# A change to a kernel

A Trainium2 kernel in raw Bass. Each change is traced through the code before it is run; then its result is given, and at the end why.

## The inputs

From the reference program:

~~~python
kernel_name = 'mk_gnn_ffn_d1_gnn_r8_90c850'
~~~

The reference program's inputs, by name, type and shape:

~~~text
x: float32 [1250, 768]
src: int32 [40000]
dst: int32 [40000]
L0_gnn_W1: float32 [768, 768]
L0_gnn_att_src1: float32 [768]
L0_gnn_att_dst1: float32 [768]
L0_gnn_b1: float32 [768]
L0_gnn_W2: float32 [768, 768]
L0_gnn_att_src2: float32 [768]
L0_gnn_att_dst2: float32 [768]
L0_gnn_b2: float32 [768]
L0_ffn_Wqk: float32 [768, 1536]
L0_ffn_bqk: float32 [1536]
L0_ffn_Wv: float32 [3, 768, 256]
L0_ffn_bv: float32 [3, 256]
L0_ffn_conv_w: float32 [256, 1, 3]
L0_ffn_conv_b: float32 [256]
L0_ffn_glob: float32 [4, 256]
L0_ffn_pos_bias: float32 [64, 64]
L0_ffn_Wg1: float32 [768, 32]
L0_ffn_bg1: float32 [32]
L0_ffn_Wg2: float32 [32, 3]
L0_ffn_bg2: float32 [3]
L0_ffn_Wp: float32 [768, 768]
L0_ffn_bp: float32 [768]
~~~

## The kernel

This version passes the check below. Parts that the changes do not touch are left out, as marked.

~~~python
import numpy as np
import concourse.bass as bass
from concourse import mybir
from contextlib import ExitStack
F32 = mybir.dt.float32
F32R = mybir.dt.float32r
BF16 = mybir.dt.bfloat16
FP16 = mybir.dt.float16
I32 = mybir.dt.int32
U16 = mybir.dt.uint16
BYTES = {F32: 4, F32R: 4, I32: 4, BF16: 2, FP16: 2, U16: 2}
ALU = mybir.AluOpType
# ... lines 13 to 16 left out
D = 768
# ... lines 18 to 20 left out
T = 125
NT = N // T
P = 128
KC = D // P
HALF = D // 2
HC = HD // P
G = 80
GE = E // G
ET = GE // T
# ... lines 30 to 33 left out
PER_TILE = G // NT
# ... lines 35 to 37 left out
WX = D + 2
LN_EPS = 1e-5
NEG_SLOPE = 0.2
# ... lines 41 to 47 left out
SCALE = HD ** -0.5
# ... lines 49 to 51 left out
class Own:
    def __init__(self, eng, sem):
        self.eng, self.sem, self.base, self.n = eng, sem, 0, 0
    def mark(self, ins):
        ins.then_inc(self.sem, 1)
        self.n += 1
    def wait(self):
        self.eng.wait_ge(self.sem, self.base + self.n)
    def done(self, ins):
        self.mark(ins)
        self.wait()
    def enter(self, i, steps):
        kept = (self.base, self.n, steps)
        self.base, self.n = self.base + self.n + i * steps, 0
        return kept
    def leave(self, kept, times):
        base, n, steps = kept
        assert self.n == steps, (self.n, steps)
        self.base, self.n = base, n + times * steps
def program(nc, x, src, dst, gnn, ffn, out):
    ctx = ExitStack()
    with ctx:
        def sem(name):
            return ctx.enter_context(nc.semaphore(name))
        BASE, TOP = 16512, 229368
        tensors = {}
        def sb(name, shape, dt, offset):
            size = int(np.prod(shape[1:])) * BYTES[dt]
            assert offset % 4 == 0 and BASE + offset + size <= TOP, (name, offset, size)
            tensors[name] = (offset, size)
            return nc.alloc_sbuf_tensor_at(name, shape, dt, offset=BASE + offset)
        def after(name):
            o, s = tensors[name]
            return (o + s + 31) // 32 * 32
        ident = sb("ident", [P, P], F32, 0)
        ones = sb("ones", [P, P], F32, after("ident"))
        gate_scale = sb("gate_scale", [T, HEADS, NT], F32, after("ones"))
        asd = sb("asd", [T, NT, 2], F32, after("gate_scale"))
        small = sb("small", [P, 64], F32, after("asd"))
        flag = sb("flag", [1, 1], I32, after("small"))
# ... lines 92 to 94 left out
        Wg = [sb("W_hi", [P, KC, WX], F32R, after("counts")), None]
        Wg[1] = sb("W_lo", [P, KC, WX], F32R, after("W_hi"))
        XT = [sb("XT_hi", [P, KC, T], F32R, after("W_lo")), None]
        XT[1] = sb("XT_lo", [P, KC, T], F32R, after("XT_hi"))
        Wraw = sb("Wraw", [P, KC, WX], F32, tensors["counts"][0])
        xall = sb("xall", [T, NT, D], F32, after("XT_lo"))
# ... lines 101 to 108 stand in the diff
        shift = sb("shift", [T, NT], F32, after("varep"))
        minus_half = sb("minus_half", [T, NT], F32, after("shift"))
        oh_src = sb("oh_src", [T, RING, ET, OHS], BF16, after("minus_half"))
        oh_win = sb("oh_win", [T, RING, ET, NT * W], BF16, after("oh_src"))
# ... lines 113 to 118 stand in the diff
        tab_high = sb("tab_high", [T, ET, G], F32, after("tab_dst"))
        e0 = tensors["H_hi"][0]
        dst_i = sb("dst_i", [G, GE], I32, e0)
        src_i = sb("src_i", [G, GE], I32, e0 + 4096)
        dst_f = sb("dst_f", [G, GE], F32, e0 + 2 * 4096)
        src_high = sb("src_high", [G, GE], F32, e0 + 3 * 4096)
        src_low = sb("src_low", [G, GE], F32, e0 + 4 * 4096)
        rel = sb("rel", [G, GE], F32, e0 + 5 * 4096)
        win = sb("win", [G, GE], F32, e0 + 6 * 4096)
        iota_i = sb("iota_i", [T, NT * W], I32, e0 + 7 * 4096)
        attb = sb("attb", [P, 2, D], F32, e0 + 8 * 4096)
        junk_w = sb("junk_w", [P, D], F32, e0 + 10 * 4096)
        tab_rel = sb("tab_rel", [T, ET, G], F32, tensors["xn"][0])
        tab_ok = sb("tab_ok", [T, ET, G], F32, after("tab_rel"))
        tab_to = sb("tab_to", [T, ET, G], F32, tensors["xt_raw"][0])
        ct_f = sb("ct_f", [T, 2, NT, T], F32, tensors["oh_src"][0])
# ... lines 135 to 140 stand in the diff
        far = sb("far", [T, N], BF16, after("prob"))
        junk = sb("junk", [T, N], BF16, after("far"))
        PT = [sb("PT_hi", [T, NT, T], F32R, after("junk")), None]
        PT[1] = sb("PT_lo", [T, NT, T], F32R, after("PT_hi"))
        rows = sb("rows", [T, D], F32, after("PT_lo"))
# ... lines 146 to 150 left out
        xnT = [sb("xnT_hi", [P, KC, N], F32R, tensors["W_hi"][0]), None]
# ... lines 152 to 158 left out
        assert after("half2") <= tensors["asb"][0]
        qT = [sb("qT_hi", [P, HC, N], F32R, tensors["H_hi"][0]), None]
# ... lines 161 to 181 left out
        assert after("ys_out") <= tensors["xnT_hi"][0]
# ... lines 183 to 193 left out
        assert after("pexp") <= tensors["w_raw"][0] and after("w_raw") <= tensors["asb"][0]
        y_in = sb("y_in", [T, NT, D], F32, tensors["xnT_hi"][0])
        x2_in = sb("x2_in", [T, NT - 1, D], F32, after("y_in"))
        assert after("x2_in") <= tensors["pexp"][0]
        yT = [sb("yT_hi", [P, 2, KC, T], F32R, tensors["qT_hi"][0]), None]
# ... lines 199 to 201 left out
        assert after("x2_last") <= tensors["v_hi"][0]
        bp_b = sb("bp_b", [T, D], F32, tensors["q_raw"][0])
# ... lines 204 to 206 left out
        def bank(b, rows, cols):
            return PS[0:rows, b, 0:cols]
        edges_in, bases_in, x_in, w_in, att_in = (sem(s) for s in
            ("edges_in", "bases_in", "x_in", "w_in", "att_in"))
        dve_counts = sem("dve_counts")
# ... lines 212 to 220 stand in the diff
        h_done, h_hi_ready, h_lo_ready = (sem(s) for s in
# ... lines 222 to 233 stand in the diff
        LAYER = [{name: sem(f"{name}_{l}") for name in (
            "bias_in", "diag_ready", "asb_turned", "asb_ready", "line_ready", "arg_ready", "exp_ready",
            "probs_ready", "probs_turned", "pt_hi", "pt_lo", "rows_done", "rows_out", "rows_turned",
            "xt_hi", "xt_lo", "msgs_done", "msgs_out")} for l in range(2)]
        ws_in, ws_hi, ws_lo, tabs_in, tri_ready = (sem(s) for s in ("ws_in", "ws_hi", "ws_lo", "tabs_in", "tri_ready"))
        group_done, group_hi, group_free, conv_ready, conv_hi = (sem(s) for s in
            ("group_done", "group_hi", "group_free", "conv_ready", "conv_hi"))
        scores_done, max_ready, pexp_ready, pexp_turned, pexp_hi, pexp_lo = (sem(s) for s in
            ("scores_done", "max_ready", "pexp_ready", "pexp_turned", "pexp_hi", "pexp_lo"))
        gate_arg, gate_exp, gate_ready = (sem(s) for s in ("gate_arg", "gate_exp", "gate_ready"))
        ys_stored = [sem("ys_stored_even"), sem("ys_stored_odd")]
        y_loaded = [sem(f"y_loaded_{n}") for n in range(len(Y_LOADS))]
        x2_loaded = [sem("x2_loaded"), sem("x2_last_loaded")]
        out_stored = [sem("out_stored_even"), sem("out_stored_odd")]
        bp_in, y_scaled, y_turned, yt_hi, yt_lo, x2_plus, proj_done, out_ready = (sem(s) for s in
# ... lines 249 to 252 left out
        def rows_in(eng, to, frm, s):
            eng.dma_start(to[0:120], frm[0:120]).then_inc(s, 16)
            eng.dma_start(to[120:T], frm[120:T]).then_inc(s, 16)
# ... lines 256 to 258 left out
        def act_line(l, d):
            L = LAYER[l]
            if not isinstance(d, int) or d >= 1:
                nc.scalar.wait_ge(L["probs_turned"], d)
            nc.scalar.activation(prob[:, :], asb[:, :, :].rearrange("p a b -> p (a b)"), ACT.Identity,
                                 bias=ad_slope[:, bass.ds(d, 1)], scale=NEG_SLOPE).then_inc(L["line_ready"], 1)
            nc.scalar.wait_ge(L["arg_ready"], d + 1)
            nc.scalar.activation(prob[:, :], prob[:, :], ACT.Exp).then_inc(L["exp_ready"], 1)
        def act_probs_high(l, d):
            L = LAYER[l]
            nc.scalar.wait_ge(L["probs_turned"], d + 1)
            nc.scalar.activation(PT[0][:, :, :], blocks(0, NT)[0:T, :, 0:T], ACT.Copy).then_inc(L["pt_hi"], 1)
        def act_rows_high(l, d):
# ... lines 272 to 275 left out
            else:
                nc.scalar.wait_ge(L["rows_turned"], d + 1)
                nc.scalar.activation(xnT[0][:, :, bass.ds(d * T, T)], blocks(row_bank(l, d), KC)[:, :, 0:T], ACT.Copy).then_inc(L["xt_hi"], 1)
        def act_normalise(d):
            nc.scalar.wait_ge(ln_ready, d + 1)
            nc.scalar.activation(xn2[:, :], rows[:, :], ACT.Identity, bias=ln2[:, 3:4], scale=ln2[:, 2:3]).then_inc(xn2_ready, 1)
        def act_messages_next(l, d):
            L = LAYER[l]
            if l == 0:
                nc.scalar.wait_ge(L["msgs_done"], d + 1)
                to = h_next[:, bass.ds(d, 1), :].rearrange("p a d -> p (a d)")
                nc.scalar.activation(to[:, 0:HALF], bank(5, T, HALF), ACT.Copy)
                nc.scalar.activation(to[:, HALF:D], bank(6, T, HALF), ACT.Copy)
                nc.scalar.activation(asd[:, bass.ds(d, 1), :].rearrange("p a b -> p (a b)"), PS[0:T, 6, HALF:HALF + 2], ACT.Copy).then_inc(L["msgs_out"], 1)
        def act_attention(l):
# ... lines 291 to 295 left out
            act.activation(asb[:, :, :], blocks(0, NT)[0:T, :, 0:T], ACT.Copy).then_inc(L["asb_ready"], 1)
# ... lines 297 to 302 left out
            if l == 0:
                act_rows_high(l, 0)
                with act.Fori(1, NT - 2) as d:
# ... lines 306 to 314 left out
            else:
                act_normalise(0)
                act_weight(0)
                with act.Fori(1, NT - 2) as d:
# ... lines 319 to 326 left out
        def dve_probs(l, d, own, stats_of=None):
            L, dve = LAYER[l], nc.vector
            cnt = counts[:, bass.ds(d, 1), :].rearrange("p a b -> p (a b)")
            ad = asd[:, bass.ds(d, 1), 1:2].rearrange("p a b -> p (a b)")
# ... lines 331 to 338 left out
            dve.tensor_scalar(prob[:, :], prob[:, :], stat[:, 2:3], 0.0, ALU.subtract, ALU.min).then_inc(L["arg_ready"], 1)
# ... lines 340 to 342 left out
            dve.scalar_tensor_tensor(prob[:, :], prob[:, :], 1.0, cnt, ALU.mult, ALU.mult, accum_out=stat[:, 3:4]).then_inc(L["probs_ready"], 1)
            dve.wait_ge(L["probs_ready"], d + 1)
            own.done(dve.reciprocal(rden[:, bass.ds(d, 1)], stat[:, 3:4]))
        PROB_STEPS = 7
        def dve_probs_low(l, d):
            L, dve = LAYER[l], nc.vector
            dve.wait_ge(L["pt_hi"], d + 1)
            dve.tensor_tensor(PT[1][:, :, :], blocks(0, NT)[0:T, :, 0:T], PT[0][:, :, :].bitcast(F32), ALU.subtract).then_inc(L["pt_lo"], 1)
        def dve_rows_out(l, d):
# ... lines 352 to 358 left out
            for h in range(2):
                part = slice(h * HALF, (h + 1) * HALF)
                dve.wait_ge(L["rows_done"], 2 * d + 1 + h)
                dve.scalar_tensor_tensor(rows[:, part], bank(3 + h, T, HALF), rden[:, bass.ds(d, 1)], other[:, part], ALU.mult, ALU.add).then_inc(L["rows_out"], 1)
        def dve_row_stats(d, own):
# ... lines 364 to 371 left out
            dve.tensor_scalar(ln2[:, 1:2], mv2[:, 1:2], LN_EPS, None, ALU.add).then_inc(var_ready, 1)
        STAT_STEPS = 3
        def dve_rows_low(l, d):
# ... lines 375 to 377 left out
            if l == 0:
                dve.scalar_tensor_tensor(XT[1][:, :, :], src, 0.0, XT[0][:, :, :].bitcast(F32), ALU.max, ALU.subtract).then_inc(L["xt_lo"], 1)
            else:
                at = bass.ds(d * T, T)
                dve.tensor_tensor(xnT[1][:, :, at], src, xnT[0][:, :, at].bitcast(F32), ALU.subtract).then_inc(L["xt_lo"], 1)
        def dve_attention(l, own):
# ... lines 384 to 390 left out
            dve.tensor_tensor(diag[:, :, :], ident[0:T, 0:T].rearrange("p (o a) -> p o a", o=1).to_broadcast([T, NT, T]),
                              asd[:, :, 0:1].to_broadcast([T, NT, T]), ALU.mult).then_inc(L["diag_ready"], 1)
# ... lines 393 to 397 left out
            if l == 0:
# ... lines 399 to 402 left out
                with dve.Fori(1, NT - 2) as d:
                    kept = own.enter(d - 1, PROB_STEPS)
# ... lines 405 to 414 left out
            else:
# ... lines 416 to 418 left out
                with dve.Fori(1, NT - 2) as d:
                    kept = own.enter(d - 1, PROB_STEPS + STAT_STEPS)
# ... lines 421 to 434 left out
        def pe_attention(l):
# ... lines 436 to 472 left out
            def next_messages(d):
                if l == 1:
                    return
                pe.wait_ge(w2_lo, 1)
# ... lines 477 to 610 left out
        def act_weight(b):
# ... lines 612 to 616 left out
            nc.scalar.activation(Ws[0][b % 3][:, :, 0:width], w_raw[:, :, 0:width], ACT.Copy).then_inc(ws_hi, 1)
        def act_columns(kind, e):
            to = (qT if kind == "q" else kT)[0]
            for n in range(HC * 3):
# ... lines 621 to 623 left out
                nc.scalar.activation(to[:, c, start:start + size], bank(6 + u % 2, P, size), ACT.Identity, bias=bias_col(kind, e, c)).then_inc(group_hi, 1)
        def act_values(e, i):
            u = USE["v", e, i]
            nc.scalar.wait_ge(group_done, u + 1)
            nc.scalar.activation(vs[0][:, i, :], bank(6 + u % 2, T, HD), ACT.Copy).then_inc(group_hi, 1)
        def act_exp(e, i):
            nc.scalar.wait_ge(max_ready, e * NT + i + 1)
            r = i % 2
            nc.scalar.activation(pexp[0:T, 0:seen(i)], PS[0:T, 0:3, :].rearrange("p b c -> p (b c)")[:, 0:seen(i)], ACT.Exp,
                                 bias=att_max[:, 2 + r:3 + r], scale=SCALE, accum_out=att_den[:, r:r + 1]).then_inc(pexp_ready, 1)
        def act_turned(e, i):
            nc.scalar.wait_ge(pexp_turned, e * NT + i + 1)
            nc.scalar.activation(pT[0][:, 0:i + 1, :], blocks(3, NT)[0:T, 0:i + 1, 0:T], ACT.Copy).then_inc(pexp_hi, 1)
        def scale(i):
# ... lines 638 to 643 left out
        def last_high(i):
# ... lines 645 to 647 left out
            nc.scalar.activation(yT[0][:, i % 2, :, :], blocks(2 * (i % 2), KC)[:, :, 0:T], ACT.Copy).then_inc(yt_hi, 1)
        def act_ffn(act):
# ... lines 650 to 653 left out
            for c in range(HC):
                act.wait_ge(conv_ready, c + 1)
                act.activation(qT[0][:, c, :], pexp[:, :], ACT.Copy).then_inc(conv_hi, 1)
# ... lines 657 to 679 left out
        def dve_columns(kind, e):
            to = qT if kind == "q" else kT
            for n in range(HC * 3):
# ... lines 683 to 685 left out
                nc.vector.scalar_tensor_tensor(to[1][:, c, start:start + size], bank(6 + u % 2, P, size), bias_col(kind, e, c),
                                               to[0][:, c, start:start + size].bitcast(F32), ALU.add, ALU.subtract).then_inc(group_free, 1)
        def dve_first_queries(own):
# ... lines 689 to 691 left out
            def queries(groups):
                for n in groups:
# ... lines 694 to 696 left out
                    dve.tensor_scalar(q_raw[:, c, 1 + start:1 + start + size], bank(6 + u % 2, P, size), bias_col("q", 0, c), None, ALU.add).then_inc(group_free, 1)
# ... lines 698 to 702 left out
            for c in range(HC):
                own.done(dve.tensor_scalar(pexp[:, :], q_raw[:, c, 1:N + 1], conv_wc[:, c, 1:2], conv_bc[:, c:c + 1], ALU.mult, ALU.add))
                own.done(dve.scalar_tensor_tensor(pexp[:, :], q_raw[:, c, 0:N], conv_wc[:, c, 0:1], pexp[:, :], ALU.mult, ALU.add))
                dve.scalar_tensor_tensor(pexp[:, :], q_raw[:, c, 2:N + 2], conv_wc[:, c, 2:3], pexp[:, :], ALU.mult, ALU.add).then_inc(conv_ready, 1)
                dve.wait_ge(conv_hi, c + 1)
                own.done(dve.tensor_tensor(qT[1][:, c, :], pexp[:, :], qT[0][:, c, :].bitcast(F32), ALU.subtract))
        def dve_values(e, i):
# ... lines 710 to 713 left out
            nc.vector.tensor_tensor(vs[1][:, i, :], bank(6 + u % 2, T, HD), vs[0][:, i, :].bitcast(F32), ALU.subtract).then_inc(group_free, 1)
        def dve_max(e, i, own):
# ... lines 716 to 718 left out
            own.done(dve.tensor_tensor(s[:, i * T:seen(i)], s[:, i * T:seen(i)], tri[:, :], ALU.add))
            own.done(dve.tensor_reduce(att_max[:, r:r + 1], s[:, 0:seen(i)], AX.X, ALU.max))
            dve.tensor_scalar(att_max[:, 2 + r:3 + r], att_max[:, r:r + 1], -SCALE, None, ALU.mult).then_inc(max_ready, 1)
        def dve_turned(e, i):
            nc.vector.wait_ge(pexp_hi, e * NT + i + 1)
            nc.vector.tensor_tensor(pT[1][:, 0:i + 1, :], blocks(3, NT)[0:T, 0:i + 1, 0:T], pT[0][:, 0:i + 1, :].bitcast(F32), ALU.subtract).then_inc(pexp_lo, 1)
        def dve_weighted(e, i, own):
# ... lines 726 to 730 left out
            dve.scalar_tensor_tensor(ys_out[:, m % 2, :], bank(6 + u % 2, T, HD), att_den[:, 2 + r:3 + r],
                                     bv_b[:, e * HD:(e + 1) * HD], ALU.mult, ALU.add).then_inc(group_free, 1)
        def dve_gate(own):
# ... lines 734 to 736 left out
            for e in range(HEADS):
                own.done(dve.tensor_tensor(gate_t[:, :, :], gate_h[:, :, :], wg2_b[:, :, e:e + 1].rearrange("p a b -> p b a").to_broadcast([T, NT, GATE]), ALU.mult))
                own.done(dve.tensor_reduce(gate_e[:, e, :], gate_t[:, :, :], AX.X, ALU.add))
                own.done(dve.tensor_scalar(gate_e[:, e, :], gate_e[:, e, :], bg2_b[:, e:e + 1], None, ALU.add))
            def less_max():
                own.done(dve.tensor_tensor(gate_c[:, 0, :], gate_e[:, 0, :], gate_e[:, 1, :], ALU.max))
                own.done(dve.tensor_tensor(gate_c[:, 0, :], gate_c[:, 0, :], gate_e[:, 2, :], ALU.max))
                dve.tensor_tensor(gate_e[:, :, :], gate_e[:, :, :], gate_c[:, 0:1, :].to_broadcast([T, HEADS, NT]), ALU.subtract).then_inc(gate_arg, 1)
            def over_sum(to, frm):
                own.done(dve.tensor_tensor(gate_c[:, 0, :], frm[:, 0, :], frm[:, 1, :], ALU.add))
                own.done(dve.tensor_tensor(gate_c[:, 0, :], gate_c[:, 0, :], frm[:, 2, :], ALU.add))
                own.done(dve.reciprocal(gate_c[:, 0, :], gate_c[:, 0, :]))
                return dve.tensor_tensor(to[:, :, :], frm[:, :, :], gate_c[:, 0:1, :].to_broadcast([T, HEADS, NT]), ALU.mult)
# ... lines 750 to 754 left out
            for e, pair in enumerate(tests):
                for n, (a_, b_, op) in enumerate(pair):
                    own.mark(dve.tensor_tensor(gate_c[:, 1 + n, :], g[a_], g[b_], op))
                own.wait()
                own.done(dve.tensor_tensor(gate_c[:, 3, :], gate_c[:, 1, :], gate_c[:, 2, :], ALU.mult))
                own.done(dve.tensor_scalar(gate_scale[:, e, :], gate_c[:, 3, :], -1.0, 1.0, ALU.mult, ALU.add))
            less_max()
            dve.wait_ge(gate_exp, 2)
            own.done(dve.tensor_tensor(gate_e[:, :, :], gate_e[:, :, :], gate_scale[:, :, :], ALU.mult))
# ... lines 764 to 766 left out
        def turned_low(i):
            nc.vector.wait_ge(yt_hi, i + 1)
            nc.vector.tensor_tensor(yT[1][:, i % 2, :, :], blocks(2 * (i % 2), KC)[:, :, 0:T], yT[0][:, i % 2, :, :].bitcast(F32), ALU.subtract).then_inc(yt_lo, 1)
# ... lines 770 to 797 left out
        def pool_weight(pool, b):
            width = WG if b == 2 else WB
            pool.wait_ge(ws_hi, b + 1)
            pool.tensor_tensor(Ws[1][b % 3][:, :, 0:width], w_raw[:, :, 0:width], Ws[0][b % 3][:, :, 0:width].bitcast(F32), ALU.subtract).then_inc(ws_lo, 1)
        TABS = 16 * 7
        def sp_ffn(sp):
            L = LAYER[1]
            sp.wait_ge(L["probs_ready"], NT)
            with nc.allow_non_contiguous_dma(reason="small tables, a column for each chunk"):
# ... lines 807 to 811 left out
            sp.dma_start(wg2_b[:, :, :].rearrange("p a b -> p (a b)"), ffn["Wg2"].rearrange("(o a) b -> o (a b)", o=1).to_broadcast([T, GATE * HEADS])).then_inc(tabs_in, 16)
            sp.dma_start(bv_b[:, :], ffn["bv"].rearrange("(o a) b -> o (a b)", o=1).to_broadcast([T, D])).then_inc(tabs_in, 16)
        @block.sync
        def _(sp):
            sp.dma_start(dst_i[:, :], dst.rearrange("(g e) -> g e", g=G)).then_inc(edges_in, 16)
# ... lines 817 to 827 stand in the diff
            for a, name in enumerate(("as", "ad")):
                sp.dma_start(attb2[:, a, :], gnn[1][name].rearrange("(o n) -> o n", o=1).to_broadcast([P, D])).then_inc(att2_in, 16)
            sp.wait_ge(counts_ready, NT)
            sp.dma_start(bias_b[:, :], gnn[0]["b"].rearrange("(o n) -> o n", o=1).to_broadcast([T, D])).then_inc(LAYER[0]["bias_in"], 16)
            sp.wait_ge(LAYER[0]["rows_out"], 2 * NT)
# ... lines 833 to 851 left out
            rows_in(sp, x_plus, xt[0], x_again)
            weight_in(0)
            for d in range(NT):
                sp.wait_ge(LAYER[1]["rows_out"], 2 * d + 2)
                rows_out_to(sp, x2r[d], rows, x2_stored)
                if d + 1 < NT:
                    rows_in(sp, x_plus, xt[d + 1], x_again)
# ... lines 859 to 864 left out
            def y_back(n):
# ... lines 866 to 869 left out
                rows_in(sp, y_in[:, tiles[0]:tiles[-1] + 1, :], y_dram.rearrange("(t p) d -> p t d", p=T)[:, tiles[0]:tiles[-1] + 1, :], y_loaded[n])
            for m in range(HEADS * NT):
# ... lines 872 to 879 left out
                if m == HEADS * NT - 3:
# ... lines 881 to 883 left out
                    rows_in(sp, x2_in, x2_dram.rearrange("(t p) d -> p t d", p=T)[:, 0:NT - 1, :], x2_loaded[0])
# ... lines 885 to 887 left out
            rows_in(sp, x2_last, x2_dram[(NT - 1) * T:N, :], x2_loaded[1])
            y_back(4)
            outr = out.rearrange("(t p) d -> t p d", p=T)
            for i in range(NT):
                sp.wait_ge(out_ready, i + 1)
# ... lines 893 to 902 stand in the diff
        @block.gpsimd
        def _(pool):
            own = Own(pool, pool_own)
# ... lines 906 to 925 stand in the diff
                pool.wait_ge(split_hi, s + 1)
                pool.tensor_tensor(H[1][:, s, :], h_next[:, s, :], H[0][:, s, :].bitcast(F32), ALU.subtract).then_inc(split_pool, 1)
            L = LAYER[1]
            pool.wait_ge(split_dve, NT // 2)
            pool.wait_ge(split_pool, NT // 2)
# ... lines 931 to 933 left out
            for d in range(NT):
                pool.wait_ge(x_again, 32 * (d + 1))
                pool.tensor_tensor(x_plus[:, :], x_plus[:, :], bias_b[:, :], ALU.add).then_inc(x_plus_ready, 1)
                pool.wait_ge(var_ready, d + 1)
                own.done(pool.tensor_tensor(ln2[:, 2:3], ln2[:, 1:2], half2[:, :], ALU.pow))
                pool.tensor_tensor(ln2[:, 3:4], ln2[:, 0:1], ln2[:, 2:3], ALU.mult).then_inc(ln_ready, 1)
                if d == 0:
                    pool_weight(pool, 0)
            pool_ffn(pool)
            pool.wait_ge(bp_in, 16)
            for i in range(NT):
# ... lines 945 to 952 stand in the diff
            nc.scalar.activation(xt_raw[:, :, :], blocks(0, KC)[:, :, 0:T], ACT.Copy).then_inc(xt_raw_ready, 1)
        def act_messages(i, n):
            nc.scalar.wait_ge(h_done, n)
            nc.scalar.activation(h_raw[:, 0:HALF], bank(5, T, HALF), ACT.Copy)
            nc.scalar.activation(h_raw[:, HALF:WX], bank(6, T, WX - HALF), ACT.Copy)
            hi = H[0][:, bass.ds(i, 1), :].rearrange("p a d -> p (a d)")
            nc.scalar.activation(hi[:, 0:HALF], bank(5, T, HALF), ACT.Copy)
            nc.scalar.activation(hi[:, HALF:D], bank(6, T, HALF), ACT.Copy).then_inc(h_hi_ready, 1)
            nc.scalar.activation(asd[:, bass.ds(i, 1), :].rearrange("p a b -> p (a b)"), PS[0:T, 6, HALF:HALF + 2], ACT.Copy).then_inc(h_free, 1)
        @block.scalar
        def _(act):
            act.dma_start(attb[:, 0, :], gnn[0]["as"].rearrange("(o n) -> o n", o=1).to_broadcast([P, D])).then_inc(att_in, 16)
            act.dma_start(attb[:, 1, :], gnn[0]["ad"].rearrange("(o n) -> o n", o=1).to_broadcast([P, D])).then_inc(att_in, 16)
            act.wait_ge(edge_rows_turned, 1)
            for b, t in ((0, tab_low), (1, tab_win)):
                for c in range(2):
                    act.activation(t[:, :, :, c].rearrange("p g t -> p t g"), bank(b, T, ET * G).rearrange("p (t g) -> p t g", t=ET), ACT.Copy)
            for b, t in ((2, tab_dst), (3, tab_high)):
# ... lines 971 to 992 stand in the diff
            for s in range(NT):
                act.wait_ge(LAYER[0]["msgs_out"], s + 2)
                act.activation(H[0][:, s, :], h_next[:, s, :], ACT.Copy).then_inc(split_hi, 1)
            act_attention(1)
            act_ffn(act)
            for i in range(1, NT):
                scale(i)
                last_high(i)
        def onehots(g, buf):
            for hot, n, tab in ((oh_src, OHS, tab_low), (oh_win, NT * W, tab_win)):
                last = nc.vector.tensor_tensor(hot[:, buf, :, :].rearrange("p t (n c) -> p t n c", c=2),
                                               iota[:, 0:n].rearrange("p (o n c) -> p o n c", o=1, c=2).to_broadcast([T, ET, n // 2, 2]),
                                               tab[:, bass.ds(g, 1), :, :].rearrange("p g t (o c) -> p (g t) o c", o=1).to_broadcast([T, ET, n // 2, 2]), ALU.is_equal)
            last.then_inc(onehots_ready, 1)
        def add_window(dve, q, buf, start):
            dve.wait_ge(group_counted, q + 1)
            cols = countsT[:, :, bass.ds(start, W)]
            nc.vector.tensor_tensor(cols, bank(3 + buf % 2, T, NT * W).rearrange("p (a b) -> p a b", a=NT), cols, ALU.add).then_inc(window_free, 1)
        def put_counts(dve, d):
            dve.wait_ge(ct_turned, d + 1)
            nc.vector.tensor_copy(counts[:, d, :].rearrange("p (a b) -> p a b", a=NT), blocks(3 * (d % 2), NT)[0:T, :, 0:T]).then_inc(counts_ready, 1)
        @block.vector
        def _(dve):
            own = Own(dve, dve_own)
            nc.vector.memset(small[:, 0:1], 0.0).then_inc(window_free, 2)
            dve.wait_ge(edges_in, 32)
            own.mark(nc.vector.tensor_copy(dst_f[:, :], dst_i[:, :]))
            own.done(nc.vector.tensor_scalar(src_high[:, :], src_i[:, :], -(T - 1) / 2, 1.0 / T, ALU.add, ALU.mult))
            own.done(nc.vector.tensor_scalar(src_high[:, :], src_high[:, :], ROUND, ROUND, ALU.add, ALU.subtract))
            own.mark(nc.vector.scalar_tensor_tensor(src_low[:, :], src_high[:, :], -float(T), src_i[:, :], ALU.mult, ALU.add))
            own.done(nc.vector.tensor_scalar(rel[:, :], dst_f[:, :], dst_f[:, 0:1], None, ALU.subtract))
            own.mark(nc.vector.scalar_tensor_tensor(win[:, :], src_high[:, :], float(W), rel[:, :], ALU.mult, ALU.add))
            own.mark(nc.vector.tensor_reduce(small[0:G, 1:2], rel[:, :], AX.X, ALU.max))
# ... lines 1026 to 1031 stand in the diff
                for a in range(2):
# ... lines 1033 to 1050 stand in the diff
            with dve.If(spread == 0):
                def add_and_fill(i, b, fill=True):
                    q = i * PER_TILE + b
                    start = dve.value_load(bases[0:1, bass.ds(q, 1)], min_val=0, max_val=N - 1)
                    if fill:
# ... lines 1056 to 1060 left out
                with dve.Fori(0, NT - 1) as i:
# ... lines 1062 to 1065 left out
            with dve.Else():
                own_counts = Own(dve, dve_counts)
                dve.wait_ge(h_lo_ready, NT)
                own_counts.mark(nc.vector.tensor_scalar(tab_rel[:, :, :], tab_dst[:, :, :], float(W), None, ALU.add))
                with dve.Fori(0, WP) as w:
                    own_counts.wait()
                    kept = own_counts.enter(w, 6)
                    own_counts.done(nc.vector.tensor_scalar(tab_rel[:, :, :], tab_rel[:, :, :], float(-W), None, ALU.add))
                    own_counts.done(nc.vector.tensor_scalar(tab_ok[:, :, :], tab_rel[:, :, :], float(W - 1), None, ALU.is_le))
                    own_counts.done(nc.vector.scalar_tensor_tensor(tab_ok[:, :, :], tab_rel[:, :, :], 0.0, tab_ok[:, :, :], ALU.is_ge, ALU.mult))
                    own_counts.done(nc.vector.scalar_tensor_tensor(tab_to[:, :, :], tab_high[:, :, :], float(W), tab_rel[:, :, :], ALU.mult, ALU.add))
                    own_counts.done(nc.vector.scalar_tensor_tensor(tab_to[:, :, :], tab_to[:, :, :], 1.0, tab_ok[:, :, :], ALU.add, ALU.mult))
                    for c in range(2):
                        last = nc.vector.tensor_scalar(tab_win[:, :, :, c].rearrange("p g t -> p t g"), tab_to[:, :, :], -1.0, None, ALU.add)
                    own_counts.mark(last)
                    with dve.Fori(0, G // 2) as j:
                        own_counts.wait()
                        for b in range(2):
                            onehots(j * 2 + b, b)
                        for b in range(2):
                            q = w * G + j * 2 + b
                            dve.wait_ge(window_free, q + 2)
# ... lines 1088 to 1108 stand in the diff
            dve_attention(0, own)
            for s in range(0, NT, 2):
                dve.wait_ge(split_hi, s + 1)
                nc.vector.tensor_tensor(H[1][:, s, :], h_next[:, s, :], H[0][:, s, :].bitcast(F32), ALU.subtract).then_inc(split_dve, 1)
            dve_attention(1, own)
            dve_ffn(dve, own)
            for i in range(NT):
# ... lines 1116 to 1122 left out
                dve.tensor_tensor(out_sb[:, i % 2, :], PS[0:T, b:b + 2, :].rearrange("p b c -> p (b c)")[:, 0:D], x2_rows(i), ALU.add).then_inc(out_ready, 1)
        @block.tensor
        def _(pe):
            pe.wait_ge(consts_ready, 3)
            pe.wait_ge(edge_rows_ready, 1)
            for b, rows in enumerate((src_low, win, dst_f, src_high)):
                for t in range(ET):
                    nc.tensor.transpose(PS[0:T, b, t * G:(t + 1) * G], rows[:, t * T:(t + 1) * T], ident[0:G, 0:G])
            nc.tensor.matmul(bank(4, 1, 1), small[0:G, 4:5], ones[0:G, 0:1], start=True, stop=True).then_inc(edge_rows_turned, 1)
            def turn_rows(i):
                pe.wait_ge(xn_ready, i + 1)
                for k in range(KC):
                    last = nc.tensor.transpose(blocks(0, KC)[:, k, 0:T], xn[:, k * P:(k + 1) * P], ident[0:T, 0:T])
                last.then_inc(xn_turned, 1)
            def messages(i, part=0, parts=1):
                todo = [(h, n) for h in range(2) for n in range(3 * KC)]
# ... lines 1139 to 1145 stand in the diff
                        pe.wait_ge(xt_lo_ready, i + 1)
                    lo, hi = ((0, HALF), (HALF, WX))[h]
                    (a, b), k = HIGH_FIRST[n // KC], n % KC
                    last = nc.tensor.matmul(bank(5 + h, T, hi - lo), XT[a][:, k, :], Wg[b][:, k, lo:hi], start=(n == 0), stop=(n == 3 * KC - 1))
                if part == parts - 1:
                    last.then_inc(h_done, 1)
            def count(q, buf):
                pe.wait_ge(onehots_ready, q + 1)
                pe.wait_ge(window_free, q + 1)
                for t in range(ET):
                    last = nc.tensor.matmul(bank(3 + buf % 2, T, NT * W), oh_src[:, buf, t, 0:T], oh_win[:, buf, t, :], start=(t == 0), stop=(t == ET - 1))
                last.then_inc(group_counted, 1)
            pe.wait_ge(tables_ready, 1)
            spread = pe.value_load(flag[0:1, 0:1], min_val=0, max_val=2 * G)
            with pe.If(spread == 0):
                with pe.Fori(0, NT) as i:
# ... lines 1162 to 1167 left out
            with pe.Else():
                with pe.Fori(0, NT) as i:
                    turn_rows(i)
                    messages(i)
                with pe.Fori(0, WP) as w:
                    with pe.Fori(0, G // 2) as j:
                        for b in range(2):
# ... lines 1175 to 1181 stand in the diff
                    last = nc.tensor.transpose(blocks(3 * (d % 2), NT)[0:T, s, 0:T], ct_f[:, d % 2, s, :], ident[0:T, 0:T])
                last.then_inc(ct_turned, 1)
            pe.wait_ge(counts_ready, NT)
            pe_attention(0)
            pe_attention(1)
# ... lines 1187 to 1223 left out
~~~

## The check

Each version is built for the chip and then run in the instruction-level simulator with its race detector on. The run must end, and the outputs must be finite and agree with the reference within bounds. A version can fail by a data race, a semaphore race, a deadlock, NaN or inf, wrong values, a read of memory that it has not written, or a refusal by the build. The simulator fills memory that was never written with NaN and refuses most reads of bytes that still belong to an earlier tile. The race detector takes semaphore waits and drains, with what follows from them, as order. Queue order serves between TensorE's matmuls and transposes, except in the row-tile case below; on another engine it does not order a compute instruction's write after an earlier compute instruction's read, whatever the distance. It also counts as data races, when nothing orders them, two engines on one PSUM bank and 32-partition quadrant, reads included; two matmuls from different row tiles of one tiling mode into one bank and quadrant; and two Pool instructions in which different Q7 cores both read or both write the same 16 partitions, the cores being counted from each operand's start partition. A wait on an engine's compute instruction covers its earlier compute instructions. Most reads of SBUF or PSUM bytes last written under another tensor's name are refused, padding included.

## Change 1, to the kernel above

~~~diff
--- before.py
+++ after.py
@@ -101,8 +101,8 @@
         xn = sb("xn", [T, D], F32, after("xall"))
         xt_raw = sb("xt_raw", [P, KC, T], F32, after("xn"))
         h_raw = sb("h_raw", [T, WX], F32, after("xt_raw"))
-        bn = sb("bn", [T, NT, 2, 6], F32, after("h_raw"))
-        mv = sb("mv", [T, NT, 2], F32, after("bn"))
+        bn = sb("bn", [T, 2, 2, 6], F32, after("h_raw"))
+        mv = sb("mv", [T, 2, 2], F32, after("bn"))
         rstd = sb("rstd", [T, NT], F32, after("mv"))
         negmean = sb("negmean", [T, NT], F32, after("rstd"))
         varep = sb("varep", [T, NT], F32, after("negmean"))
@@ -113,6 +113,10 @@
         countsT = sb("countsT", [T, NT, CTW], U16, after("oh_win"))
         iota = sb("iota", [T, NT * W], FP16, after("countsT"))
         bases = sb("bases", [1, G], I32, after("iota"))
+        junk_x = sb("junk_x", [T, D], BF16, after("bases"))
+        sums = sb("sums", [T, NT], F32, after("junk_x"))
+        mean_root = sb("mean_root", [T, NT], F32, after("sums"))
+        eps = sb("eps", [T, 1], F32, after("mean_root"))
         tab_low = sb("tab_low", [T, G, ET, 2], FP16, after("Wraw"))
         tab_win = sb("tab_win", [T, G, ET, 2], FP16, after("tab_low"))
         tab_dst = sb("tab_dst", [T, ET, G], F32, after("tab_win"))
@@ -135,6 +139,7 @@
         Wraw2 = sb("Wraw2", [P, KC, WX], F32, tensors["xall"][0])
         attb2 = sb("attb2", [P, 2, D], F32, after("Wraw2"))
         product = sb("product", [P, D], F32, after("attb2"))
+        product_p = sb("product_p", [P, D], F32, tensors["xn"][0])
         h_next = sb("h_next", [T, NT, D], F32, tensors["xall"][0])
         asb = sb("asb", [T, NT, T], F32, after("xall"))
         prob = sb("prob", [T, N], F32, after("asb"))
@@ -212,9 +217,10 @@
         pool_own, dve_own, act_own = sem("pool_own"), sem("dve_own"), sem("act_own")
         consts_ready = sem("consts_ready")
         edge_rows_ready, edge_rows_turned, tables_ready = sem("edge_rows_ready"), sem("edge_rows_turned"), sem("tables_ready")
-        stats_ready, scale_ready = sem("stats_ready"), sem("scale_ready")
+        x_head_in, stats_ready, sums_ready, means_ready, squares_ready, rstd_ready = (sem(s) for s in
+            ("x_head_in", "stats_ready", "sums_ready", "means_ready", "squares_ready", "rstd_ready"))
         att_cols_ready = sem("att_cols_ready")
-        w_hi_ready, w_lo_ready = sem("w_hi_ready"), sem("w_lo_ready")
+        w_hi_ready, w_lo_ready, att_hi_ready = sem("w_hi_ready"), sem("w_lo_ready"), sem("att_hi_ready")
         xn_ready, xn_turned, xt_raw_ready, xt_hi_ready, xt_lo_ready = (sem(s) for s in
             ("xn_ready", "xn_turned", "xt_raw_ready", "xt_hi_ready", "xt_lo_ready"))
         h_free = sem("h_free")
@@ -222,12 +228,12 @@
             ("h_done", "h_hi_ready", "h_lo_ready"))
         onehots_ready, group_counted, window_free = (sem(s) for s in
             ("onehots_ready", "group_counted", "window_free"))
-        countsT_zero, countsT_ready = sem("countsT_zero"), sem("countsT_ready")
-        ct_conv, ct_diag, ct_turned, counts_ready = (sem(s) for s in
-            ("ct_conv", "ct_diag", "ct_turned", "counts_ready"))
+        countsT_filled, countsT_ready = sem("countsT_filled"), sem("countsT_ready")
+        ct_conv, ct_turned, counts_ready = (sem(s) for s in
+            ("ct_conv", "ct_turned", "counts_ready"))
         out_in = sem("out_in")
-        w2_in, att2_in, att2_cols, w2_hi, w2_lo = (sem(s) for s in
-            ("w2_in", "att2_in", "att2_cols", "w2_hi", "w2_lo"))
+        w2_in, att2_in, product_ready, att2_act, att2_dve, w2_hi, w2_lo = (sem(s) for s in
+            ("w2_in", "att2_in", "product_ready", "att2_act", "att2_dve", "w2_hi", "w2_lo"))
         split_hi, split_dve, split_pool = (sem(s) for s in ("split_hi", "split_dve", "split_pool"))
         half_ready, x_again, x_plus_ready, x2_stored, var_ready, ln_ready, xn2_ready = (sem(s) for s in
             ("half_ready", "x_again", "x_plus_ready", "x2_stored", "var_ready", "ln_ready", "xn2_ready"))
@@ -817,11 +823,11 @@
             sp.dma_start(src_i[:, :], src.rearrange("(g e) -> g e", g=G)).then_inc(edges_in, 16)
             with nc.allow_non_contiguous_dma(reason="the first destination of each group"):
                 sp.dma_start(bases[:, :], dst.rearrange("(o g e) -> o g e", g=G, o=1)[:, :, 0]).then_inc(bases_in, 16)
+            xr = x.rearrange("(t p) d -> p t d", p=T)
+            rows_in(sp, xall[:, 0:2, :], xr[:, 0:2, :], x_head_in)
             for c in range(KC):
                 sp.dma_start(Wraw[:, c, 0:D], gnn[0]["W"][c * P:(c + 1) * P, :]).then_inc(w_in, 16)
-            xr = x.rearrange("(t p) d -> p t d", p=T)
-            rows_in(sp, xall[:, 0:5, :], xr[:, 0:5, :], x_in)
-            rows_in(sp, xall[:, 5:NT, :], xr[:, 5:NT, :], x_in)
+            rows_in(sp, xall[:, 2:NT, :], xr[:, 2:NT, :], x_in)
             sp.wait_ge(xn_ready, NT)
             for c in range(KC):
                 sp.dma_start(Wraw2[:, c, 0:D], gnn[1]["W"][c * P:(c + 1) * P, :]).then_inc(w2_in, 16)
@@ -893,10 +899,11 @@
                 rows_out_to(sp, outr[i], out_sb[:, i % 2, :], out_stored[i % 2])
             for p in range(2):
                 sp.wait_ge(out_stored[p], 32 * NT // 2)
-        def rows_split(pool, i, n):
+        def turned_rows_low(pool, n):
             pool.wait_ge(xt_hi_ready, n)
             pool.wait_ge(xt_raw_ready, n)
             pool.tensor_tensor(XT[1][:, :, :], xt_raw[:, :, :], XT[0][:, :, :].bitcast(F32), ALU.subtract).then_inc(xt_lo_ready, 1)
+        def messages_low(pool, i, n):
             pool.wait_ge(h_hi_ready, n)
             pool.tensor_tensor(H[1][:, bass.ds(i, 1), :].rearrange("p a d -> p (a d)"), h_raw[:, 0:D],
                                H[0][:, bass.ds(i, 1), :].rearrange("p a d -> p (a d)").bitcast(F32), ALU.subtract).then_inc(h_lo_ready, 1)
@@ -906,20 +913,46 @@
             own.mark(pool.memset(ident[:, :], 0.0))
             pool.memset(ones[:, :], 1.0).then_inc(consts_ready, 1)
             pool.memset(minus_half[:, :], -0.5).then_inc(h_free, 1)
+            own.mark(pool.memset(eps[:, :], LN_EPS))
             own.done(pool.iota(iota_i[:, :], pattern=[[1, NT * W]], base=0, channel_multiplier=0))
             pool.tensor_copy(iota[:, :], iota_i[:, :]).then_inc(consts_ready, 1)
             pool.affine_select(out=ident[:, :], in_=ident[:, :], compare_op=ALU.not_equal, fill=1.0,
                                base=0, pattern=[[-1, P]], channel_multiplier=1).then_inc(consts_ready, 1)
-            pool.memset(countsT[:, :, :].rearrange("p a b -> p (a b)").bitcast(mybir.dt.uint32), 0).then_inc(countsT_zero, 1)
+            own.done(pool.memset(countsT[:, :, :].rearrange("p a b -> p (a b)").bitcast(mybir.dt.uint32), 0))
+            pool.wait_ge(consts_ready, 3)
+            for t in range(NT):
+                last = pool.tensor_copy(countsT[:, t, t * T:(t + 1) * T], ident[0:T, 0:T])
+            last.then_inc(countsT_filled, 1)
             pool.wait_ge(consts_ready, 3)
             pool.wait_ge(stats_ready, 1)
-            own.done(pool.tensor_tensor(rstd[:, :], varep[:, :], minus_half[:, :], ALU.pow))
-            pool.tensor_tensor(shift[:, :], negmean[:, :], rstd[:, :], ALU.mult).then_inc(scale_ready, 1)
+            own.done(pool.tensor_tensor(rstd[:, 0:2], varep[:, 0:2], minus_half[:, 0:2], ALU.pow))
+            pool.tensor_tensor(shift[:, 0:2], negmean[:, 0:2], rstd[:, 0:2], ALU.mult).then_inc(rstd_ready, 1)
             pool.wait_ge(w_hi_ready, 1)
-            pool.tensor_tensor(Wg[1][:, :, :], Wraw[:, :, :], Wg[0][:, :, :].bitcast(F32), ALU.subtract).then_inc(w_lo_ready, 1)
-            with pool.Fori(0, NT - 1) as i:
-                rows_split(pool, i, i + 1)
-            rows_split(pool, NT - 1, NT)
+            pool.tensor_tensor(Wg[1][:, :, 0:D], Wraw[:, :, 0:D], Wg[0][:, :, 0:D].bitcast(F32), ALU.subtract).then_inc(w_lo_ready, 1)
+            pool.wait_ge(att_hi_ready, 1)
+            pool.tensor_tensor(Wg[1][:, :, D:WX], Wraw[:, :, D:WX], Wg[0][:, :, D:WX].bitcast(F32), ALU.subtract).then_inc(w_lo_ready, 1)
+            pool.wait_ge(sums_ready, 1)
+            pool.tensor_scalar(mean_root[:, 2:NT], sums[:, 2:NT], -D ** -1.5, None, ALU.mult).then_inc(means_ready, 1)
+            own.mark(pool.tensor_scalar(negmean[:, 2:NT], sums[:, 2:NT], -1.0 / D, None, ALU.mult))
+            with pool.Fori(0, NT - 2) as i:
+                kept = own.enter(i, 2)
+                turned_rows_low(pool, i + 1)
+                pool.wait_ge(squares_ready, i + 1)
+                at = bass.ds(i + 2, 1)
+                own.done(pool.tensor_tensor(varep[:, at], sums[:, at], eps[:, :], ALU.add))
+                own.done(pool.tensor_tensor(rstd[:, at], varep[:, at], minus_half[:, 0:1], ALU.pow))
+                pool.tensor_tensor(shift[:, at], negmean[:, at], rstd[:, at], ALU.mult).then_inc(rstd_ready, 1)
+                messages_low(pool, i, i + 1)
+                own.leave(kept, NT - 2)
+            for i in (NT - 2, NT - 1):
+                turned_rows_low(pool, i + 1)
+                messages_low(pool, i, i + 1)
+            pool.wait_ge(w2_in, 16 * KC)
+            pool.wait_ge(att2_in, 32)
+            for c in range(KC):
+                if c:
+                    pool.wait_ge(att2_act, c)
+                pool.tensor_tensor(product_p[:, :], Wraw2[:, c, 0:D], attb2[:, 0, :], ALU.mult).then_inc(product_ready, 1)
             pool.wait_ge(w2_hi, 1)
             pool.tensor_tensor(Wg[1][:, :, :], Wraw2[:, :, :], Wg[0][:, :, :].bitcast(F32), ALU.subtract).then_inc(w2_lo, 1)
             for s in range(1, NT, 2):
@@ -945,8 +978,15 @@
                 pool.wait_ge(x2_loaded[i // (NT - 1)], 32)
                 pool.tensor_tensor(x2_rows(i), x2_rows(i), bp_b[:, :], ALU.add).then_inc(x2_plus, 1)
         def normalise(i):
+            nc.scalar.wait_ge(rstd_ready, i if not isinstance(i, int) or i >= 2 else 1)
             nc.scalar.activation(xn[:, :], xall[:, bass.ds(i, 1), :].rearrange("p a d -> p (a d)"), ACT.Identity,
                                  bias=shift[:, bass.ds(i, 1)], scale=rstd[:, bass.ds(i, 1)]).then_inc(xn_ready, 1)
+        def squares(i):
+            at = bass.ds(i, 1)
+            if not isinstance(i, int):
+                nc.scalar.wait_ge(squares_ready, i - 2)
+            nc.scalar.activation(junk_x[:, :], xall[:, at, :].rearrange("p a d -> p (a d)"), ACT.Square, bias=mean_root[:, at], scale=D ** -0.5,
+                                 accum_out=sums[:, at]).then_inc(squares_ready, 1)
         def act_rows(i, n):
             nc.scalar.wait_ge(xn_turned, n)
             nc.scalar.activation(XT[0][:, :, :], blocks(0, KC)[:, :, 0:T], ACT.Copy).then_inc(xt_hi_ready, 1)
@@ -971,22 +1011,39 @@
                 act.activation(t[:, :, :].rearrange("p a b -> p (a b)"), bank(b, T, ET * G), ACT.Copy)
             act.activation(flag[:, :], bank(4, 1, 1), ACT.Copy).then_inc(tables_ready, 1)
             act.wait_ge(w_in, 16 * KC)
+            act.activation(Wg[0][:, :, 0:D], Wraw[:, :, 0:D], ACT.Copy).then_inc(w_hi_ready, 1)
+            normalise(0)
+            act_rows(0, 1)
+            normalise(1)
             act.wait_ge(att_cols_ready, 1)
-            act.activation(Wg[0][:, :, :], Wraw[:, :, :], ACT.Copy).then_inc(w_hi_ready, 1)
-            act.wait_ge(scale_ready, 1)
-            normalise(0)
-            with act.Fori(0, NT - 1) as i:
+            act.activation(Wg[0][:, :, D:WX], Wraw[:, :, D:WX], ACT.Copy).then_inc(att_hi_ready, 1)
+            act.wait_ge(x_in, 32)
+            for i in range(2, NT):
+                last = act.activation(xall[:, i, :], xall[:, i, :], ACT.Copy, accum_out=sums[:, i:i + 1])
+            last.then_inc(sums_ready, 1)
+            act.wait_ge(means_ready, 1)
+            squares(2)
+            act_messages(0, 1)
+            with act.Fori(1, NT - 2) as i:
                 act_rows(i, i + 1)
                 normalise(i + 1)
+                squares(i + 2)
                 act_messages(i, i + 1)
-            act_rows(NT - 1, NT)
-            act_messages(NT - 1, NT)
+            for i in (NT - 2, NT - 1):
+                act_rows(i, i + 1)
+                if i + 1 < NT:
+                    normalise(i + 1)
+                act_messages(i, i + 1)
             act.wait_ge(countsT_ready, 1)
             for d in range(NT):
                 if d >= 2:
                     act.wait_ge(ct_turned, d - 1)
                 act.activation(ct_f[:, d % 2, :, :], countsT[:, :, d * T:(d + 1) * T], ACT.Copy).then_inc(ct_conv, 1)
-            act.wait_ge(att2_cols, 1)
+                if d < KC:
+                    act.wait_ge(product_ready, d + 1)
+                    act.activation(product_p[:, :], product_p[:, :], ACT.Copy, accum_out=Wraw2[:, d, D:D + 1]).then_inc(att2_act, 1)
+            act.wait_ge(att2_act, KC)
+            act.wait_ge(att2_dve, 1)
             act.activation(Wg[0][:, :, :], Wraw2[:, :, :], ACT.Copy).then_inc(w2_hi, 1)
             act_attention(0)
             act.wait_ge(LAYER[0]["rows_done"], 2 * NT)
@@ -1026,6 +1083,16 @@
             own.done(nc.vector.tensor_reduce(small[0:G, 2:3], rel[:, :], AX.X, ALU.min))
             own.done(nc.vector.tensor_scalar(small[0:G, 3:4], small[0:G, 1:2], float(W - 1), None, ALU.is_gt))
             nc.vector.scalar_tensor_tensor(small[0:G, 4:5], small[0:G, 2:3], 0.0, small[0:G, 3:4], ALU.is_lt, ALU.add).then_inc(edge_rows_ready, 1)
+            dve.wait_ge(x_head_in, 32)
+            for i in range(2):
+                for h in range(2):
+                    last = nc.vector.bn_stats(bn[:, i, h, :], xall[:, i, h * HALF:(h + 1) * HALF])
+            own.done(last)
+            for i in range(2):
+                last = nc.vector.bn_aggr(mv[:, i, :], bn[:, i, :, :])
+            own.done(last)
+            own.mark(nc.vector.tensor_scalar(negmean[:, 0:2], mv[:, :, 0], -1.0, None, ALU.mult))
+            nc.vector.tensor_scalar(varep[:, 0:2], mv[:, :, 1], LN_EPS, None, ALU.add).then_inc(stats_ready, 1)
             dve.wait_ge(w_in, 16 * KC)
             dve.wait_ge(att_in, 32)
             for c in range(KC):
@@ -1033,18 +1100,8 @@
                     own.done(nc.vector.tensor_tensor_reduce(out=junk_w[:, :], in0=Wraw[:, c, 0:D], in1=attb[:, a, :], scale=1.0, scalar=0.0,
                                                             op0=ALU.mult, op1=ALU.add, accum_out=Wraw[:, c, D + a:D + a + 1]))
             nc.vector.memset(small[:, 5:6], 0.0).then_inc(att_cols_ready, 1)
-            dve.wait_ge(x_in, 64)
-            for i in range(NT):
-                for h in range(2):
-                    last = nc.vector.bn_stats(bn[:, i, h, :], xall[:, i, h * HALF:(h + 1) * HALF])
-            own.done(last)
-            for i in range(NT):
-                last = nc.vector.bn_aggr(mv[:, i, :], bn[:, i, :, :])
-            own.done(last)
-            own.mark(nc.vector.tensor_scalar(negmean[:, :], mv[:, :, 0], -1.0, None, ALU.mult))
-            nc.vector.tensor_scalar(varep[:, :], mv[:, :, 1], LN_EPS, None, ALU.add).then_inc(stats_ready, 1)
             dve.wait_ge(consts_ready, 3)
-            dve.wait_ge(countsT_zero, 1)
+            dve.wait_ge(countsT_filled, 1)
             dve.wait_ge(tables_ready, 1)
             dve.wait_ge(bases_in, 16)
             spread = dve.value_load(flag[0:1, 0:1], min_val=0, max_val=2 * G)
@@ -1088,21 +1145,17 @@
                             add_window(dve, q, b, w * W)
                     own_counts.leave(kept, WP)
             nc.vector.memset(small[:, 0:1], 0.0).then_inc(countsT_ready, 1)
-            def attention_columns(n):
-                c, a = n // 2, n % 2
-                if n == 0:
+            def attention_column(c):
+                if c == 0:
                     dve.wait_ge(w2_in, 16 * KC)
                     dve.wait_ge(att2_in, 32)
-                own.done(nc.vector.tensor_tensor_reduce(out=product[:, :], in0=Wraw2[:, c, 0:D], in1=attb2[:, a, :], scale=1.0, scalar=0.0,
-                                                        op0=ALU.mult, op1=ALU.add, accum_out=Wraw2[:, c, D + a:D + a + 1]))
+                own.done(nc.vector.tensor_tensor_reduce(out=product[:, :], in0=Wraw2[:, c, 0:D], in1=attb2[:, 1, :], scale=1.0, scalar=0.0,
+                                                        op0=ALU.mult, op1=ALU.add, accum_out=Wraw2[:, c, D + 1:D + 2]))
             for d in range(NT):
-                dve.wait_ge(ct_conv, d + 1)
-                nc.vector.tensor_tensor(ct_f[:, d % 2, d, :], ct_f[:, d % 2, d, :], ident[0:T, 0:T], ALU.add).then_inc(ct_diag, 1)
                 if d < KC:
-                    attention_columns(2 * d)
-                    attention_columns(2 * d + 1)
-                    if d == KC - 1:
-                        nc.vector.memset(small[:, 6:7], 0.0).then_inc(att2_cols, 1)
+                    attention_column(d)
+                if d == KC - 1:
+                    nc.vector.memset(small[:, 6:7], 0.0).then_inc(att2_dve, 1)
                 if d >= 1:
                     put_counts(dve, d - 1)
             put_counts(dve, NT - 1)
@@ -1139,7 +1192,7 @@
                 size = len(todo) // parts
                 for h, n in todo[part * size:(part + 1) * size]:
                     if (h, n) == (0, 0):
-                        pe.wait_ge(w_lo_ready, 1)
+                        pe.wait_ge(w_lo_ready, 2)
                         pe.wait_ge(xt_hi_ready, i + 1)
                         pe.wait_ge(h_free, i + 1)
                     if (h, n) == (0, 2 * KC):
@@ -1175,7 +1228,7 @@
                             count(w * G + j * 2 + b, b)
             pe.wait_ge(h_free, NT + 1)
             for d in range(NT):
-                pe.wait_ge(ct_diag, d + 1)
+                pe.wait_ge(ct_conv, d + 1)
                 if d >= 2:
                     pe.wait_ge(counts_ready, d - 1)
                 for s in range(NT):
~~~

### Trace

1. Hunks in order.
- `bn` and `mv` shrink to two tiles.
- `junk_x`, `sums`, `mean_root` and `eps` are added after `bases`. `product_p` is laid over `xn`.
- Semaphores: `scale_ready`, `countsT_zero`, `ct_diag` and `att2_cols` go. `x_head_in`, `sums_ready`, `means_ready`, `squares_ready`, `rstd_ready`, `att_hi_ready`, `countsT_filled`, `product_ready`, `att2_act` and `att2_dve` come.
- SP loads tiles 0:2 first on `x_head_in`, then 2:NT on `x_in`.
- Pool: `rows_split` becomes two helpers, `eps` is filled, identities go into `countsT`, `rstd` is made per tile, the `Wg[1]` split comes in two parts, and `product_p` products are made.
- ACT: sums, `squares`, a reordered prologue, and reductions of `product_p`.
- DVE: stats for tiles 0 and 1 only, no diagonal add, one attention column per chunk.
- PE: `w_lo_ready` 2 and `ct_conv` d + 1.

2. Sizes. NT comes from left-out lines; two facts fit NT = 8: the old load split at 5 and `NT // 2` pairs. `bn` loses 288 bytes and `mv` 48, while the new tail adds about 1.6 KiB (junk_x 1536, three small ones). The total rests on left-out lines, so no space sum is formed.

3. Loads. `rows_in` makes two DMAs of 16. `x_head_in` reaches 32 and DVE waits for 32; `x_in` now reaches 32 and ACT waits for 32. The full counts are needed in both cases. DVE reads only tiles 0 and 1, and ACT touches tiles 2 to 7 after `x_in`. This agrees.

4. First statistics. DVE marks `negmean[:, 0:2]`, and `varep[:, 0:2]` carries `stats_ready`; the wait covers the earlier one. Pool then does `rstd[:, 0:2]` with `own.done`, and `shift[:, 0:2]` gives `rstd_ready` = 1. `normalise(0)` and `normalise(1)` wait for 1. Later columns are disjoint.

5. Pool's counter. `eps` is marked and the following `own.done(iota)` waits for it. In the loop `own.enter(i, 2)` goes with exactly two `own.done` calls. The base includes the mark on `negmean[:, 2:NT]`, so the loop's first `own.done` covers it before `shift` reads it. No assert fires.

6. Counts of `rstd_ready` and `squares_ready`. Pool trip i = 0 treats tile 2 and makes `rstd_ready` 2; trip 5 treats tile 7 and makes it 7. ACT's `normalise(2)` at i = 1 waits for 2, a middle `normalise(4)` for 4, and `normalise(7)` after the loop for 7. `squares(2)` makes 1; `squares(3)` waits for 1 before overwriting `junk_x`; `squares(7)` waits for 5. Pool waits i + 1, 1 to 6, and six increments exist. Counts close.

7. Could the new ACT prologue deadlock? ACT after `normalise(1)` waits `att_cols_ready` (DVE, depending on loads only), then `x_in`, then `means_ready`. Pool reaches that after `w_hi_ready`, `att_hi_ready` and `sums_ready`, all issued by ACT earlier. `act_messages(0, 1)` waits `h_done` 1, needing `xt_lo_ready` 1 from Pool trip 0, which precedes Pool's wait on `squares_ready`. Pool trip 0 needs `squares_ready` 1, and `squares(2)` stands before `act_messages(0, 1)`. There is no cycle.

8. `xn`, `XT`, `h_raw` reuse. `normalise(1)` follows `act_rows(0, 1)`, whose wait on `xn_turned` 1 closes the PE reads. `act_messages(1, 2)` overwrites `h_raw` after `h_done` 2, which needs `xt_lo_ready` 2, a Pool instruction behind `messages_low(0)`. Ordered.

9. The life of `sums`. ACT fills `sums[:, 2:8]` by accumulator outputs, and `last.then_inc(sums_ready, 1)` covers all six. Pool then issues
`pool.tensor_scalar(mean_root[:, 2:NT], sums[:, 2:NT], ...).then_inc(means_ready, 1)` and after it
`own.mark(pool.tensor_scalar(negmean[:, 2:NT], sums[:, 2:NT], ...))`.
ACT waits `means_ready` 1 and runs `squares(2)`, whose `accum_out=sums[:, at]` writes column 2. Is the `negmean` read finished by then? `means_ready` belongs to the instruction in front of it, so the wait says nothing about the later one. `pool_own` carries its mark, but ACT never waits on that semaphore in these lines. `squares(2)` has an integer argument, so it skips the `squares_ready` wait as well. Nothing orders Pool's read of `sums[:, 2]` with ACT's write of it. The Trainium skill's architecture page says the engines run in parallel and synchronise only through semaphores.

10. Do the other columns share this? `squares(3)` comes after `act_messages(0, 1)`, hence after `h_done` 1 and `xt_lo_ready` 1, a Pool instruction behind `negmean`. Only column 2 is exposed, and it is exposed on every execution. If the read came late, tile 2's mean would be taken from its variance.

11. Weight halves. ACT copies 0:D while DVE fills columns D and D + 1 of `Wraw`, disjoint bytes. Column copies wait `att_cols_ready`. PE waits `w_lo_ready` 2, so both parts stand.

12. Counts. Pool's `own.done` ends the `countsT` memset and `consts_ready` 3 covers `ident`; the copies end in `countsT_filled`, which DVE waits on. The identity lands at tile t, columns t*T, which becomes `ct_f[:, d % 2, d, :]`, where the old addition stood. PE's `ct_conv` wait covers ACT's conversion.

13. `product_p`. Pool has passed `xt_hi_ready` 8, which follows `xn_turned` 8, so PE is done with `xn`. `att2_act` c protects each rewrite, and ACT waits for KC and for `att2_dve` before reading `Wraw2`. In the `dve.Else()` branch, however, DVE uses `tab_rel` on the same `xn` bytes after `h_lo_ready` NT while Pool may already write `product_p`; the only waits between are `w2_in` and `att2_in`. That is a second unordered pair, but only if the spread branch is taken, which the input decides.

14. Ranking. The pair on `sums[:, 2]` is met first and on every path: Pool's `negmean` read against ACT's `squares(2)` accumulator write. The `product_p` pair is later and conditional. The forecast is a data race reported by the detector on `sums`.

Verdict before the run: it fails with a data race (chance of passing: 4 in 100).

### Result

The version failed with a data race.

~~~text
RaceCondition: Single-core race (core 0)
WRITE(sums_80) without proper synchronization with prior op READ(sums_80) which is Pool instruction #29, but this WRITE is only synchronized with Pool instructions through #28.
Prior Instruction I-466 :  PL TensorScalarPtr out=[dt.float32@negmean_70_set+2:[[10, 125], [1, 8]]] in=[dt.float32@sums_80_set+2:[[10, 125], [1, 8]], -0.0013020833333333333] op0=AluOpType.mult reverse0=False op1=AluOpType.bypass reverse1=False apply_transpose=False is_tensor_scalar_addr=False is_scalar_tensor_tensor=False is_tensor_tensor_scan=False negate_second_output=False  update:S[pool_own]++1
Current Instruction I-699 : ACT Activation wait:S[means_ready]>=1 out=[dt.bfloat16@junk_x_79_set:[[768, 125], [1, 768]], dt.float32@sums_80_set+2:[[10, 125], [1, 1]]] in=[dt.float32@xall_63_set+1536:[[7680, 125], [1, 768]], dt.float32@mean_root_81_set+2:[[10, 125], [1, 1]], 0.03608439182435161, 0] func=ActivationFunctionType.Square  update:S[squares_ready]++1
~~~

## Trying a fix

Step 9 found it: I-466 is Pool's `negmean` read of `sums`, I-699 is ACT's `squares(2)`, and `means_ready` covers Pool only through #28. The wait must cover both reads; swapping them suffices. Step 13's unordered `product_p` needs a wait for DVE's last `tab_rel` use, `countsT_ready`.

~~~diff
--- before.py
+++ after.py
@@ -933,6 +933,6 @@
             pool.tensor_tensor(Wg[1][:, :, D:WX], Wraw[:, :, D:WX], Wg[0][:, :, D:WX].bitcast(F32), ALU.subtract).then_inc(w_lo_ready, 1)
             pool.wait_ge(sums_ready, 1)
+            own.mark(pool.tensor_scalar(negmean[:, 2:NT], sums[:, 2:NT], -1.0 / D, None, ALU.mult))
             pool.tensor_scalar(mean_root[:, 2:NT], sums[:, 2:NT], -D ** -1.5, None, ALU.mult).then_inc(means_ready, 1)
-            own.mark(pool.tensor_scalar(negmean[:, 2:NT], sums[:, 2:NT], -1.0 / D, None, ALU.mult))
             with pool.Fori(0, NT - 2) as i:
                 kept = own.enter(i, 2)
@@ -948,4 +948,5 @@
                 turned_rows_low(pool, i + 1)
                 messages_low(pool, i, i + 1)
+            pool.wait_ge(countsT_ready, 1)
             pool.wait_ge(w2_in, 16 * KC)
             pool.wait_ge(att2_in, 32)
~~~

A wait on `means_ready` now covers the earlier `negmean` instruction, so both reads of `sums` precede `squares(2)`. No count changes. The new Pool wait depends on DVE's counting, which needs from Pool only work issued before it, so no cycle forms; ACT waits for the same count before it needs `product_ready`. The remaining risk is a second race behind the first, likely in left-out attention lines that reuse these bytes. Chance of passing: 84 in 100.

The patched version passed the check.

The run tests both edits together: the race on `sums` is gone and no other is reported; it was not run on a chip. The swap cures the fault without a new wait. The result does not show whether `dve.Else()` ran, so the `countsT_ready` wait is not proven by it. That wait holds back Pool's first product on both branches and gives up its overlap with DVE's counting. The later products already wait for `att2_act`, which ACT raises only after its own wait for `countsT_ready`. The offset of `product_p` or of `tab_rel` is another place to mend.

## Why change 1 failed

The rule that decides the case is the check's: a wait on an engine's compute instruction covers its earlier compute instructions, not its later ones. Before the change there was no `sums` to overwrite: DVE made all the statistics in separate buffers.

On a chip the missing order is real: the Trainium skill's architecture page says engines run in parallel and synchronise only through semaphores. Harm is possible but its occurrence is unclear; not run.

The trace in hindsight. The forecast before the change was right. Step 9 decided it, and step 10 rightly confines it to column 2. The guess in step 2, "two facts fit NT = 8", is false: the message prints rows of 10 and `2:NT` as 8 columns, so NT is 10. Hence `bn` loses 384 bytes, not "288", and `mv` 64, not "48". Step 3's "tiles 2 to 7" is 2 to 9. Step 6's "trip 5 treats tile 7" as the last is trip 7, tile 9, and "six increments exist" is eight; its "`normalise(7)` after the loop for 7" is `normalise(9)` for 9, and Pool's waits, "1 to 6", are 1 to 8. Step 9's "`sums[:, 2:8]`" and "all six" are 2:10 and eight. Step 13's "`xt_hi_ready` 8" and "`xn_turned` 8" are 10. The counts still close. Step 13's second pair concerns Pool's first product alone, as each later one waits for `att2_act`. PE's part in steps 7, 8 and 10 rests partly on left-out lines.

To carry over. When a compute instruction reuses a buffer for a later result, list every reader of the old contents on each engine, the writer's own included (TensorE's matmuls and transposes among themselves apart), and check that the writer's waits, or for its own engine a drain, cover each of them. For a compute reader the awaited increment may sit on that reader, on a later compute instruction or a later drain of its engine, or further along a chain of waits that starts from one of these; an increment on an earlier instruction alone does not cover it.
